# A change to a kernel

A Trainium2 kernel in raw Bass. Each change is traced through the code before it is run; then its result is given, and at the end why.

## The inputs

From the reference program:

~~~python
kernel_name = 'mk_flamingo_gated_d4_seqx_r8_b9ae39'
~~~

The reference program's inputs, by name, type and shape:

~~~text
x: float32 [8, 56, 128]
ctx_1024: float32 [8, 1500, 128]
mask_BxS2_ff1: float32 [8, 1500]
mask_BxS2_bk0: bool [8, 1500]
g_xattn: float32 [4]
g_ffn: float32 [4]
L0_xattn_wq: float32 [128, 128]
L0_xattn_wk: float32 [128, 128]
L0_xattn_wv: float32 [128, 128]
L0_xattn_ln_gamma: float32 [128]
L0_xattn_ln_beta: float32 [128]
L0_xattn_dense_w: float32 [128, 128]
L0_xattn_dense_b: float32 [128]
L0_ffn_w_gate: float32 [512, 128]
L0_ffn_w_up: float32 [512, 128]
L0_ffn_w_down: float32 [128, 512]
L1_xattn_q_w: float32 [128, 128]
L1_xattn_q_b: float32 [128]
L1_xattn_k_w: float32 [128, 128]
L1_xattn_k_b: float32 [128]
L1_xattn_v_w: float32 [128, 128]
L1_xattn_v_b: float32 [128]
L1_xattn_o_w: float32 [128, 128]
L1_xattn_o_b: float32 [128]
L1_ffn_router_w: float32 [16, 128]
L1_ffn_gate_up_w: float32 [16, 128, 256]
L1_ffn_down_w: float32 [16, 128, 128]
L1_ffn_shared_gate_w: float32 [256, 128]
L1_ffn_shared_up_w: float32 [256, 128]
L1_ffn_shared_down_w: float32 [128, 256]
L2_xattn_ln_x_w: float32 [128]
L2_xattn_ln_x_b: float32 [128]
L2_xattn_ln_l_w: float32 [128]
L2_xattn_ln_l_b: float32 [128]
L2_xattn_Wq: float32 [128, 512]
L2_xattn_Wkv: float32 [128, 1024]
L2_xattn_q_scale: float32 [64]
L2_xattn_k_scale: float32 [64]
L2_xattn_Wo: float32 [512, 128]
L2_xattn_ln_o_w: float32 [128]
L2_xattn_ln_o_b: float32 [128]
L2_ffn_w1: float32 [512, 128]
L2_ffn_b1: float32 [512]
L2_ffn_w2: float32 [128, 512]
L2_ffn_b2: float32 [128]
L2_ffn_gamma: float32 [128]
L2_ffn_beta: float32 [128]
L3_xattn_Wv: float32 [128, 128]
L3_xattn_Wk: float32 [128, 128]
L3_xattn_Wq: float32 [128, 128]
L3_xattn_Wo: float32 [128, 128]
L3_xattn_bo: float32 [128]
L3_ffn_gate_w: float32 [8, 128]
L3_ffn_gate_up_w: float32 [8, 1024, 128]
L3_ffn_down_w: float32 [8, 128, 512]
~~~

## The kernel

This version passes the check below. Parts that the changes do not touch are left out, as marked.

~~~python
from contextlib import ExitStack, contextmanager
import numpy as np
import concourse.bass as bass
from concourse import mybir
F32 = mybir.dt.float32
F16 = mybir.dt.float16
BF16 = mybir.dt.bfloat16
U8 = mybir.dt.uint8
ALU = mybir.AluOpType
ACT = mybir.ActivationFunctionType
AX = mybir.AxisListType
D = 128
B = 8
S = 56
N = B * S
NT = 4
TT = N // NT
# ... lines 18 to 103 left out
MAX_BANKS, TURN = (4, 5, 7), 24
MAX_AHEAD = 32
MAX_ORDER = [(0, u) for u in range(24)]
for _b in range(1, B):
    MAX_ORDER += [(_b, u) for u in range(4)] + [(_b - 1, TURN)] + [(_b, u) for u in range(4, 24)]
MAX_ORDER.append((B - 1, TURN))
# ... lines 110 to 114 left out
        self.eng, self.sem, self.n, self.turns = eng, sem, 0, None
# ... lines 116 to 125 left out
        before = self.n
# ... lines 127 to 133 left out
        self.eng, self.sem, self.n = eng, sem, 0
# ... lines 135 to 137 left out
def max_bank_of(b, u):
    return MAX_BANKS[MAX_ORDER.index((b, u)) % 3]
# ... lines 140 to 143 left out
def build(nc, io, out):
    ctx = ExitStack()
    with ctx:
        def sb(name, shape, dt=F32):
            return ctx.enter_context(nc.sbuf_tensor(name, shape, dt))[tuple(slice(0, n) for n in shape)]
        def sem(name):
            return ctx.enter_context(nc.semaphore(name))
        d_cln = nc.dram_tensor("d_cln", (B, KP, KT * D), F32).ap()
        d_clnT = nc.dram_tensor("d_clnT", (B, D, 2, C), F16).ap()
        d_k3 = nc.dram_tensor("d_k3", (B, 4, 4, 16, C), F16).ap()
# ... lines 154 to 156 left out
        d_latT = nc.dram_tensor("d_latT", (D, 2, N), F16).ap()
        d_rl = nc.dram_tensor("d_rl", (N, H8), F32).ap()
        ps = ctx.enter_context(nc.psum_tensor("ps", [128, 8, 512], F32))
        cst = sb("cst", [D, CST_N])
        sel = sb("sel", [D, 2, 4, D], F16)
# ... lines 162 to 165 left out
        tg = sb("tg", [D, 8])
# ... lines 167 to 177 left out
        w_k2h = sb("w_k2h", [D, 2, I2], F16)
# ... lines 179 to 187 left out
        gm4 = sb("gm4", [D, 4], F16)
# ... lines 189 to 196 left out
        def spread(name, rows=TT, n=NT):
            return vec[0:rows, V128.index(name), :].unsqueeze(1).broadcast_to([rows, n, D])
        ARENA = 35100
        arena = sb("arena", [D, ARENA])
        at = [0]
        def carve(shape, dt=F32):
            n = int(np.prod(shape[1:]))
            words = n if dt == F32 else (n + 1) // 2
            a = arena[0:shape[0], at[0]:at[0] + words]
            at[0] += words
            assert at[0] <= ARENA, at[0]
            if dt != F32:
                a = a.bitcast(dt)
            if len(shape) == 2:
                return a
            names = "abcd"[:len(shape) - 1]
            return a.rearrange("p (" + " ".join(names) + ") -> p " + " ".join(names),
                               **dict(zip(names[1:], shape[2:])))
        c_in = [carve([KP, KT, D]) for _ in range(2)]
        clnT1 = carve([D, 2, C], F16)
        clnT = [carve([D, 2, C], F16), clnT1]
        at[0] = 6144
# ... lines 219 to 226 left out
        at[0] = CTX_TOP
        cln = [carve([KP, KT, D]) for _ in range(2)]
        at[0] = LATE_AT
        late_k3 = [carve([D, 2, 500], F16) for _ in range(SETS)]
        late_v = [carve([KP, 4 * D]) for _ in range(SETS)]
        late_k = [carve([D, 500]) for _ in range(2)]
        at[0] = SQK_AT
        sqk = carve([KP, SQ, I2])
        at[0] = 32520
        wraw = carve([D, 5, FF])
        at[0] = 0
# ... lines 238 to 259 left out
        exs = [carve([D, N]) for _ in range(2)]
        core_end = at[0]
        at[0] = big2_at
        psum2 = [carve([KP, N]) for _ in range(2)]
        rden = carve([D, N])
        at[0] = core_end
        kvs = carve([D, B, D + 16])
        kvt = carve([D, B, D])
        ktmp_at = at[0]
        at0 = carve([S, B, D])
        rd0 = carve([S, B, 16])
        at[0] += NT * D
        c56T = carve([D, N])
        k1T = carve([D, N])
        q1T = carve([D, N + 8])
        v1 = carve([D, B, 8, 2, HD16 + 1])
        w_l1 = carve([D, 4, D])
        w_col1 = carve([D, 2])
        kblk = [carve([D, 2, 16, SP]) for _ in range(2)]
        at[0] = 28586
        m1 = carve([D, 2, 16])
        o1 = carve([D, D])
        w_r1 = carve([D, 16])
        sm16 = carve([TT, 8, NT, 16])
        wts = carve([TT, NT, E1])
        l1_end = at[0]
        ktmp = arena[:, ktmp_at:ktmp_at + B * D].rearrange("p (b n) -> p b n", b=B)
        at[0] = core_end
        sc1 = [carve([D, 16, SP]) for _ in range(2)]
        pr1 = [carve([D, 16, SP]) for _ in range(2)]
        pT1 = arena[:, big2_at - NT * FF:big2_at - NT * FF + 8 * D].rearrange("p (h n) -> p h n", h=8)
        at[0] = core_end
        clnT_s = [carve([D, 2, CL], F16) for _ in range(2)]
        cln_s = [carve([KP, KT + 1, D]) for _ in range(2)]
        qtT = carve([D, 2, H8, N], F16)
        latT = carve([D, 2, N], F16)
        ctxT = carve([D, H8, N])
        qT2 = ctxT
        sscl = [carve([KP, N]) for _ in range(2)]
        pexp = [carve([KP, N]) for _ in range(2)]
        rnl = carve([S, B, H8])
        at[0] = max(at[0], l1_end)
        m2 = carve([D, H8, D])
        w_kT2 = carve([D, 4, D])
        w_vT2 = carve([D, 4, D])
        w_o2 = carve([D, 4, D])
        w_q2 = carve([D, I2])
        qk_col = carve([D, 2])
        at[0] = core_end
        kst = [carve([D, 4, C], F16) for _ in range(3)]
        v3s = [carve([KP, KT, 192]) for _ in range(2)]
        q3 = arena[:, big_at:big_at + 2 * N].bitcast(F16).rearrange("p (g n) -> p g n", g=4)
        v3c = [arena[0:KP, big2_at + KT * D * p:big2_at + KT * D * p + KT * D].rearrange("p (j d) -> p j d", j=KT) for p in range(2)]
        q_hi = carve([D, N], F16)
        q_lo = carve([D, N], F16)
        qst3 = carve([D, B, 4, 4, S], F16)
        p3 = [carve([KP, 16, S]) for _ in range(2)]
        o3 = carve([D, B, 4, S])
        mx3 = [carve([TT, 2, 4, 3]) for _ in range(2)]
# ... lines 319 to 324 stand in the diff
        xTh = carve([D, 2, N], F16)
        q_z = wex[0][0:TT, 0:FF].rearrange("p (t d) -> p t d", t=NT)
        q_y = wex[0][0:TT, FF:2 * FF].rearrange("p (t d) -> p t d", t=NT)
        q_xT = wex[1][:, N:2 * N]
        qT0 = arena[:, 28762:28762 + N]
        q_st = wex[1][0:TT, 2 * N:2 * N + 24].rearrange("p (t n) -> p t n", t=NT)
        q_mv = wex[1][0:TT, 2 * N + 24:2 * N + 32].rearrange("p (t n) -> p t n", t=NT)
        q_ve, q_rs, q_nb, q_half = (wex[1][0:TT, 2 * N + 32 + 4 * k:2 * N + 36 + 4 * k] for k in range(4))
        ld_c = [sem(f"context_loaded{i}") for i in range(2)]
        ld_q = sem("queries_loaded")
        q_rows, q_act, q_pe, q_pool = sem("query_norms"), sem("queries_act"), sem("queries_pe"), sem("queries_pool")
        ld_t = [sem(f"turned_context_loaded{i}") for i in range(2)]
        ld_a = [sem(f"first_weights_loaded{i}") for i in range(3)]
        ld_w = sem("weights_loaded")
        a_ready = sem("first_weights_ready")
        st = [sem(f"context_results_stored{i}") for i in range(2)]
        a_full, a_free = sem("act_banks_full"), sem("act_banks_free")
        d_full, d_free = sem("dve_banks_full"), sem("dve_banks_free")
        wsum_in, wsum = sem("weight_sums_ready"), sem("weight_sums_summed")
        w_ready = sem("weights_ready")
        lk_full, lk_taken = sem("later_keys_full"), sem("later_keys_taken")
        lv_full, lv_taken = sem("later_values_full"), sem("later_values_taken")
        l_lo = sem("later_keys_remainders")
        h_used = sem("first_hidden_banks_used")
        ld_x = [sem(f"later_context_loaded{k}") for k in range(4)]
        st_l = [sem(f"later_results_stored{i}") for i in range(SETS)]
        c_var, c_sd = sem("context_variance"), sem("context_deviation")
        l0_var, l0_sd = sem("l0_variance"), sem("l0_deviation")
        l0_kn, l0_kaff = sem("l0_keys_normalised"), sem("l0_keys_affine")
        l0_w, l0_rhs = sem("l0_value_weights"), sem("l0_rhs_ready")
        l0_kp = sem("l0_kprime_ready")
        k_hi_ready, cln_hi = sem("l3_k_hi_ready"), sem("context_hi_ready")
        qt_hi = sem("l2_queries_hi_ready")
        sq_used = sem("l2_squares_used")
        acc_full, acc_used = sem("kv_sums_full"), sem("kv_sums_used")
        rn_sq, rn_sd = sem("l2_key_squares"), sem("l2_key_norms")
        dve_s, pool_s = sem("dve_steps"), sem("pool_steps")
        pe_passed = sem("tensor_waits_passed")
        operand, product = sem("operand_ready"), sem("product_ready")
        to_act, from_act = sem("act_input_ready"), sem("act_output_ready")
        ln_var, ln_rstd = sem("variance_ready"), sem("rstd_ready")
        ctx_done = sem("context_pass_done")
        h_in = [sem(f"hidden_products{m}") for m in range(2)]
        h_rows, h_turned, h_cols = sem("hidden_tile_ready"), sem("hidden_tile_turned"), sem("hidden_tile_copied")
        l0_att = sem("l0_attention_ready")
        l0_blk, l0_kv, l0_num = sem("l0_block_weights"), sem("l0_joined_sums"), sem("l0_numerators")
        l0_st, l0_ld = sem("l0_attention_stored"), sem("l0_attention_loaded")
        l1_ld, l1_zero = sem("l1_loaded"), sem("l1_padding_set")
        l1_kv, l1_ak = sem("l1_keys_values_products"), sem("l1_keys_values_copied")
        l1_k, l1_sr = sem("l1_keys_ready"), sem("l1_scores_read")
        l1_kq, l1_s, l1_m = sem("l1_key_blocks"), sem("l1_scores"), sem("l1_shifted")
        l1_p, l1_t, l1_pt = sem("l1_probs"), sem("l1_probs_transposed"), sem("l1_probsT_ready")
        l1_o, l1_on, l1_ot = sem("l1_out"), sem("l1_out_normalised"), sem("l1_out_transposed")
        l1_done = sem("l1_pair_done")
        ex_ld = [sem(f"expert_loaded{i}") for i in range(2)]
        ex_ldd = [sem(f"expert_down_loaded{i}") for i in range(2)]
        ex_hi, ex_split = sem("expert_weights_hi_ready"), sem("expert_weights_split")
        ex_gu, ex_act, ex_h = sem("expert_gate_up"), sem("expert_activated"), sem("expert_hidden")
        ex_dn, ex_w, ex_acc = sem("expert_down"), sem("expert_weighted"), sem("expert_added")
        ld_m = sem("layer_weights_loaded")
        st_m = sem("latents_stored")
        l2_ld = [sem(f"l2_loaded{i}") for i in range(2)]
        l2_s, l2_sc, l2_p, l2_pv = sem("l2_sim"), sem("l2_scaled"), sem("l2_probs"), sem("l2_pv_tile")
        l2_m = sem("l2_joined_matrices")
        ld_rn = sem("latent_key_norms_loaded")
        l2_zero = sem("l2_queries_zeroed")
        l2_kn = sem("l2_latent_key_norms")
        l2_acc, l2_den = sem("l2_probs_added"), sem("l2_denominators")
        l2_done = sem("l2_batch_done")
        l3_ld = [[sem(f"l3_keys_loaded{i}_{u}") for u in range(2)] for i in range(3)]
# ... lines 395 to 400 stand in the diff
        l3_dg, l3_sh, l3_row = sem("l3_maxima_ready"), sem("l3_maxima_turned"), sem("l3_shift_rows_ready")
        l3_s0 = sem("l3_sim_upper_heads")
        l3_s, l3_p, l3_pv, l3_o = sem("l3_sim"), sem("l3_probs"), sem("l3_pv_tile"), sem("l3_out_copied")
        l3_done = sem("l3_attention_done")
        st_out = sem("out_stored")
        lat_ready, l3_free, out_ready = sem("latents_ready"), sem("l2_memory_free"), sem("out_ready")
        def query_masks(eng, b, src):
            eng.tensor_tensor(qst3[:, b:b + 1].rearrange("p o g h q -> p (o g) h q"),
                              src.unsqueeze(2).broadcast_to([D, 4, 4, S]),
                              gm4.unsqueeze(1).unsqueeze(3).broadcast_to([D, 4, 4, S]), ALU.mult).then_inc(l3_q, 1)
        block = ctx.enter_context(nc.Block())
        def batch(t, b):
            names = "abcd"[:len(t.shape) - 2]
            return t[bass.ds(b, 1)].rearrange("o p " + " ".join(names) + " -> (o p) " + " ".join(names))
        k3_in = d_k3.rearrange("n g e (d s) c -> n (g e d) s c", s=2)
        def later_context(u):
            at = 500 * ((u - 12) % 3)
            return wex[(u - 12) // 3][:, at:at + 500] if u < 18 else arena[:, SQK_AT + 500 * (u - 18):][:, 0:500]
        def keys_taken(u):
            return (a_free, 3 + a_uses(u) + 7) if u < B else (lk_taken, u - B + 1)
        def values_taken(u):
            return (a_free, 3 + a_uses(u) + 8) if u < B else (lv_taken, u - B + 1)
        @block.sync
        def _(sp):
            def load_context(b, p):
                src = io["ctx"][bass.ds(b, 1)].rearrange("o (p j) d -> (o p) j d", j=KT)
                sp.dma_start(c_in[p][0:112], src[0:112]).then_inc(ld_c[p], 16)
                sp.dma_start(c_in[p][112:KP], src[112:KP]).then_inc(ld_c[p], 16)
            def load_turned(b, p):
                sp.dma_start(cT[p].rearrange("p j n -> p (j n)"), batch(io["ctxT"], b)).then_inc(ld_t[p], 16)
            n_first = 4
            first = [[(ident, io["cst"][:, 0:D]),
                      (vec[:, 0:n_first, :], io["vec"][0:n_first].unsqueeze(0).broadcast_to([D, n_first, D]))],
                     [(w_k3, io["L3_wkT"]), (w_l0[:, 0, :], io["L0_wk"]), (w_l0[:, 1, :], io["L0_wv"])],
                     [(w_v3, io["L3_wvT"]), (em, io["mask"].rearrange("b (p j) -> p b j", j=KT)), (w_k2, io["L2_wk"])]]
            for k, loads in enumerate(first):
                for dst, src in loads:
                    sp.dma_start(dst, src).then_inc(ld_a[k], 16)
                if k == 0:
                    sp.dma_start(x, io["x"].rearrange("(t p) d -> p t d", p=TT)).then_inc(ld_q, 16)
                    load_turned(0, 0)
                    sp.dma_start(w_q0, io["L0_wq"]).then_inc(ld_q, 16)
                    load_context(0, 0)
            load_context(1, 1)
            load_turned(1, 1)
            rest = [(wraw, io["wquant"]), (cst[:, D:CST_N], io["cst"][:, D:CST_N]),
                    (vec[:, n_first:, :], io["vec"][n_first:].unsqueeze(0)
                     .broadcast_to([D, len(V128) - n_first, D])),
                    (sel, io["sel"]), (kmask, io["kmask"].rearrange("b (p j) -> p b j", j=KT)),
                    (w_d0, io["L0_wd"]), (w_r3, io["L3_router"]), (w_q3, io["L3_wqT"]),
                    (w_o3, io["L3_woT"]), (qks, io["qks"].unsqueeze(0).broadcast_to([D, 2, HD8])),
                    (b1v, io["b1"].unsqueeze(0).broadcast_to([D, FF])),
                    (gates, io["gates"].unsqueeze(0).broadcast_to([D, 8]))]
            def store_results(b, p, more=True):
                sp.wait_ge(d_free, 6 * b + 3 + 3)
                sp.dma_start(batch(d_cln, b), cln[p].rearrange("p j d -> p (j d)")).then_inc(st[p], 16)
# ... lines 457 to 546 left out
            def load_keys3(b, p, part):
                cols = (slice(0, 500), slice(500, C))[part]
# ... lines 549 to 598 left out
        def _(pe):
# ... lines 600 to 752 left out
            for r in range(2):
                pe.matmul(ps[SP * r:SP * r + S, 2, :], cs("mean", 1)[:, 0:S],
                          head_parity(vec[0:1, V128.index("L1_vb"), :], r).unsqueeze(1).broadcast_to([1, B, 8, HD16]),
# ... lines 756 to 933 left out
            def pv2(b, p, t):
                rows = KP if t < KT else S
                if t == 0:
                    pe.wait_ge(l2_done, b + 1)
                pe.wait_ge(l2_p, (KT + 1) * b + t + 3)
                pe.matmul(ps[0:D, 4 + 2 * p, 0:N], cln_s[p][0:rows, t, :], pexp[(t + p) % 2][0:rows],
                          start=(t == 0), stop=(t == KT)).then_inc(l2_pv, 1)
            def denominators2(b, p):
                pe.wait_ge(l2_acc, (KT + 1) * (b + 1) + 2)
                pe.matmul(ps[0:D, 5 + 2 * p, 0:N], cs("mean", KP), psum2[p], start=True, stop=True).then_inc(l2_den, 1)
            def batch2(b, p, loads, first=False, more=True):
                for t in range(KT + 1):
                    if t + 2 <= KT:
                        sim2(b, p, t + 2)
                    elif more:
                        if t + 2 == KT + 1:
                            pe.wait_ge(l2_ld[1 - p], 80 * loads)
                        sim2(b + 1, 1 - p, t + 1 - KT)
                    pv2(b, p, t)
                    if t == 1 and not first:
                        denominators2(b - 1, 1 - p)
            pe.wait_ge(l2_ld[0], 80)
            sim2(0, 0, 0)
            sim2(0, 0, 1)
            batch2(0, 0, 1, first=True)
            batch2(1, 1, 2)
            with pe.Fori(1, B // 2 - 1) as i:
                for p in range(2):
                    batch2(2 * i + p, p, i + 1 + p)
            batch2(B - 2, 0, B // 2)
            batch2(B - 1, 1, None, more=False)
            denominators2(B - 1, 1)
            for t in range(NT):
                pe.wait_ge(l2_done, 2 * t + 4)
                for h in range(H8):
                    mm = pe.matmul(ps[0:TT, 0, D * t:D * t + D], ctxT[:, h, TT * t:TT * t + TT], m2[:, h, :],
                                   start=(h == 0), stop=(h == H8 - 1))
            mm.then_inc(product, 1)
            keep_clock(48, 7)
            pe.wait_ge(w_ready, 2)
            quantised_ffn(1, 3, 1, 4)
            keep_clock(23, 7)
            op.next()
            transposes(z, 0)
            keep_clock(3, 7)
            op.next()
            pe.matmul(ps[0:D, 1, 0:N], w_q3[:, :], xT, start=True, stop=True).then_inc(product, 1)
            keep_clock(6, 7)
            op.next()
            for g in range(4):
                pe.matmul(ps[0:D, g, 0:N], sel[:, 0, g, :], q_hi, start=True, stop=False)
                mm = pe.matmul(ps[0:D, g, 0:N], sel[:, 1, g, :], q_lo, start=False, stop=True)
            mm.then_inc(product, 1)
            def max_bank(bn, u):
                at = MAX_ORDER.index((bn, u))
# ... lines 989 to 995 stand in the diff
            def max_sim(bn, u):
                third, g, r = u // 8, u % 8 // 2, u % 2
                if u == 0:
                    pe.wait_ge(l3_q, bn + 1)
                if u in (0, 8):
                    pe.wait_ge(l3_ld[bn % 3][third], 128 * (bn // 3 + 1))
                q = qst3[64 * r:64 * r + 64, bn:bn + 1, g, 2 * r:2 * r + 2, :]
                pe.matmul(ps[0:TT, max_bank(bn, u), 0:500], q.rearrange("p o h q -> p (o h q)"),
                          kst[bn % 3][64 * r:64 * r + 64, g, 500 * third:500 * third + 500],
                          start=True, stop=True).then_inc(l3_mx[r], 1)
            def turn_maxima(bn):
                pe.wait_ge(l3_dg, bn + 1)
                pe.transpose(ps[0:D, max_bank(bn, TURN), 0:TT], m3.rearrange("p r n -> p (r n)"), ident[0:TT, 0:TT])\
                    .then_inc(l3_sh, 1)
            def sim3(b, t):
                pe.wait_ge(l3_p, KT * b + t + 1)
                if t == 0:
                    pe.wait_ge(l3_row, 2 * (b + 1))
                for g in range(4):
                    for r in range(2):
                        rows = slice(64 * r, 64 * r + 64)
                        mm = pe.matmul(ps[0:KP, 2 * (t % 2) + r, 112 * g:112 * g + 112],
                                       kst[b % 3][rows, g, KP * t:KP * t + KP],
                                       qst3[rows, b:b + 1, g, 2 * r:2 * r + 2, :].rearrange("p o h q -> p (o h q)"),
                                       start=True, stop=True)
                        if r == 0 and g == 3:
                            mm.then_inc(l3_s0, 1)
                mm.then_inc(l3_s, 1)
            def pv3(b, p, t):
                pe.wait_ge(l3_p, KT * b + t + 3)
                for g in range(4):
                    pe.matmul(ps[32 * g:32 * g + 32, 6, 0:168], v3s[p][:, t, 32 * g:32 * g + 32],
                              p3[t % 2][:, 3 * g:3 * g + 3, :].rearrange("p h q -> p (h q)"),
                              start=(t == 0), stop=(t == KT - 1), skip_group_check=True)
                for g in range(4):
                    mm = pe.matmul(ps[32 * g:32 * g + 16, 6, 168:224], v3s[p][:, t, 128 + 16 * g:144 + 16 * g],
                                   p3[t % 2][:, 12 + g, :], start=False, stop=(t == KT - 1), skip_group_check=True)
                mm.then_inc(l3_pv, 1)
            def batch3(b, p):
                for t in range(KT):
                    if t + 1 < KT:
                        sim3(b, t + 1)
                    elif b + 1 < B:
                        sim3(b + 1, 0)
                    for n in range(2):
                        ahead = 2 * (KT * b + t) + MAX_AHEAD + n
                        if ahead < 24 * B:
                            max_sim(ahead // 24, ahead % 24)
                    if t == KT - 3 and b + 1 < B:
                        turn_maxima(b + 1)
                    if t == 0:
                        pe.wait_ge(l3_v, b + 1)
                        pe.wait_ge(l3_o, b + 1)
                    pv3(b, p, t)
            pe.wait_ge(l3_pad, 12 * 16)
# ... lines 1051 to 1107 left out
        def _(act):
# ... lines 1109 to 1117 left out
            def take_later(u, k, keys, values):
# ... lines 1119 to 1124 left out
                act.copy(late_k3[h][:, 0, :], ps[0:D, k[0], 0:500])
                act.copy(late_k[u % 2], ps[0:D, k[0], 0:500]).then_inc(keys_taken(u)[0], 1)
                act.wait_ge(*values)
                act.copy(late_v[h], ps[0:KP, k[1], :]).then_inc(values_taken(u)[0], 1)
# ... lines 1129 to 1136 left out
            def context(b, p, loads, first=False, more=True):
                if first:
# ... lines 1139 to 1146 left out
                    act.copy(q_xT, ps[0:D, 6, 0:N]).then_inc(q_act, 1)
# ... lines 1148 to 1154 left out
                for u in range(6):
# ... lines 1156 to 1159 left out
                    act.copy(kraw[:, 2 * u:2 * u + 2, :], src[:, :, 0, :]).then_inc(a_free, 1)
# ... lines 1161 to 1166 left out
                if first:
                    act.wait_ge(q_pe, 3)
                    act.copy(qT0, ps[0:D, 6, 0:N]).then_inc(q_act, 1)
# ... lines 1170 to 1172 left out
                for u in range(3):
                    act.wait_ge(d_full, 6 * b + 3 + u + 1)
                    act.copy(clnT[p][:, 0, 500 * u:500 * u + 500], ps[0:D, 3 + u, 0:500]).then_inc(cln_hi, 1)
# ... lines 1176 to 1181 left out
            act.activation(tg[:, :], gates[:, :], ACT.Tanh).then_inc(from_act, 1)
# ... lines 1183 to 1196 left out
            for r in range(2):
                act.wait_ge(l1_kv, 3 + r)
                rows = slice(SP * r, SP * r + S)
                act.copy(v1[rows, :, :, r, 0:HD16], ps[rows, 2, :].rearrange("p (b h d) -> p b h d", b=B, h=8))\
                    .then_inc(l1_ak, 1)
            later(10, 11, 12)
            act.activation(qss[0:1, 2, 0:1], tg[0:1, 0:1], ACT.Silu)
# ... lines 1204 to 1212 left out
            act.activation(qss[0:1, 2, 0:1], tg[0:1, 0:1], ACT.Exp)
            def heads_joined1(i):
                act.wait_ge(l1_ot, i + 1)
                act.copy(xT2[:, 2 * i * S:2 * (i + 1) * S].rearrange("p (e s) -> p e s", e=2),
                         ps[0:D, 7, 0:D].rearrange("p (e s) -> p e s", e=2)[:, :, 0:S]).then_inc(l1_done, 1)
            def probs1(i):
# ... lines 1219 to 1221 left out
                act.activation(pr1[i % 2], sc1[i % 2], ACT.Exp).then_inc(l1_p, 1)
# ... lines 1223 to 1225 left out
            for i in range(NT):
                if i + 1 < NT:
                    probs1(i + 1)
                if i < 2:
                    later(22 + i)
                act.wait_ge(l1_t, i + 1)
                if i:
                    act.wait_ge(l1_o, i)
                act.copy(pT1.rearrange("p (k h) n -> p k (h n)", k=2), ps[0:D, 2 + 2 * (i % 2):4 + 2 * (i % 2), :])\
                    .then_inc(l1_pt, 1)
                if i > 1:
                    heads_joined1(i - 2)
            heads_joined1(NT - 2)
            heads_joined1(NT - 1)
            act.wait_ge(l2_m, 1)
            act.copy(m2.rearrange("p (c r) n -> p r c n", r=2),
                     ps[0:D, 6:8, :].rearrange("p r (c n) -> p r c n", c=4)).then_inc(l2_m, 1)
            def silu1(e, p):
                act.wait_ge(ex_gu, e + 1)
                act.activation(exs[p], ps[0:D, 2 + 2 * p, 0:N], ACT.Silu).then_inc(ex_act, 1)
            silu1(0, 0)
            silu1(1, 1)
            act.wait_ge(to_act, 1)
            act.activation(sm16[:, 6], sm16[:, 0], ACT.Sigmoid).then_inc(from_act, 1)
            with act.Fori(1, E1 // 2) as i:
                for p in range(2):
                    silu1(2 * i + p, p)
            for t in range(NT):
                act.wait_ge(product, PRODUCT["latent_q"] + t)
                act.activation(big2[:, t, :], ps[0:TT, t, :], ACT.Square).then_inc(from_act, 1)
            act.wait_ge(to_act, 2)
            act.activation(qss[:, 2, :], qss[:, 0, :], ACT.Sqrt).then_inc(from_act, 1)
            act.wait_ge(product, PRODUCT["latent_k"])
            for t in range(NT):
                act.activation(big3[:, t, :], ps[0:TT, 4 + t, :], ACT.Square).then_inc(from_act, 1)
            act.wait_ge(product, PRODUCT["latent_qT"])
            act.wait_ge(l2_zero, 1)
            act.copy(qT2[64:D, 1::2, :], ps[64:D, 0:4, 0:N]).then_inc(from_act, 1)
            act.wait_ge(to_act, 3)
            act.activation(qss[:, 1, :], qss[:, 1, :], ACT.Sqrt).then_inc(from_act, 1)
            for half in range(2):
                act.wait_ge(product, PRODUCT["queries2"] + half)
                for h in range(4 * half, 4 * half + 4):
                    act.copy(qtT[:, 0, h, :], ps[0:D, (4 + h) % 8, 0:N]).then_inc(qt_hi, 1)
            with act.Fori(0, B // 2) as i:
                for p in range(2):
                    b = 2 * i + p
                    for t in range(KT + 1):
                        n = (KT + 1) * b + t
                        rows = KP if t < KT else S
                        act.wait_ge(l2_sc, n + 3)
                        act.wait_ge(l2_pv, n + 1)
                        act.wait_ge(l2_acc, n + 1)
                        bias = kbias[:, bass.ds(b, 1), t] if t < KT else lbias[0:S, :]
                        act.activation(pexp[(t + p) % 2][0:rows], sscl[(t + p) % 2][0:rows], ACT.Exp, bias=bias)\
                            .then_inc(l2_p, 1)
            for t in range(NT):
                act.wait_ge(to_act, 4 + t)
                act.activation(big2[:, t, :], big[:, t, :], ACT.Gelu).then_inc(from_act, 1)
# ... lines 1285 to 1300 stand in the diff
                    act.wait_ge(l3_s0, n + 1)
                    act.wait_ge(l3_s, n + 1)
                    act.wait_ge(l3_pv, n + 1)
                    act.activation(p3[t % 2].rearrange("p (k h) q -> p k (h q)", k=2),
                                   ps[0:KP, 2 * (t % 2):2 * (t % 2) + 2, 0:8 * S], ACT.Exp).then_inc(l3_p, 1)
# ... lines 1306 to 1312 stand in the diff
            act.copy(wh3[0][:, 0, :], wex[0][:, 0:2 * FF]).then_inc(ex_hi, 1)
            def split_hi3(e, p, loads):
                act.wait_ge(ex_ld[p], 16 * (E1 // G1 // 2) + 16 * loads)
                if not isinstance(e, int) or e > 1:
                    act.wait_ge(ex_gu, E1 + 4 * (e - 1))
                act.copy(wh3[p][:, 0, :], wex[p][:, 0:2 * FF]).then_inc(ex_hi, 1)
            def gelu3(e, p, loads, more=True):
                for c in range(4):
                    act.wait_ge(ex_gu, E1 + 4 * e + c + 1)
                    act.activation(exs[c % 2], ps[0:D, 2 + 2 * (c % 2), 0:N], ACT.Gelu).then_inc(ex_act, 1)
                    if c == 0 and more:
                        split_hi3(e + 1, 1 - p, loads)
            gelu3(0, 0, 1)
            act.wait_ge(to_act, 8)
            act.activation(sm8[:, 0], sm8[:, 7], ACT.Exp).then_inc(from_act, 1)
            gelu3(1, 1, 2)
            with act.Fori(1, E3 // 2 - 1) as i:
                for p in range(2):
                    gelu3(2 * i + p, p, i + 1 + p)
            gelu3(E3 - 2, 0, E3 // 2)
            gelu3(E3 - 1, 1, None, more=False)
        @block.gpsimd
        def _(pool):
            for p in range(2):
                pool.nop().then_inc(st[p], 32)
            pool.nop().then_inc(ex_acc, 2)
            ch = Chain(pool, pool_s)
            rs = [0]
            def rsqrt_of(out, var, power):
                rs[0] += 1
                pool.wait_ge(ln_var, rs[0])
                pool.tensor_tensor(out, var, power, ALU.pow).then_inc(ln_rstd, 1)
            pool.wait_ge(ld_a[0], A_LOADS[0] * 16)
            for _ in range(2):
                rsqrt_of(q_rs, q_ve, q_half)
            pool.wait_ge(q_act, 3)
            gain, bias = (vec[0:TT, V128.index(n), :].unsqueeze(1).broadcast_to([TT, NT, D]) for n in ("L0_g", "L0_b"))
            ch.link(pool.tensor_tensor(q_y, q_y, gain, ALU.mult))
            ch.link(pool.tensor_tensor(q_y, q_y, bias, ALU.add))
            pool.tensor_scalar(q_y, q_y, 0.0, 1e-6, ALU.max, ALU.add).then_inc(q_pool, 1)
            pool.wait_ge(ld_a[2], A_LOADS[2] * 16)
            def remainders(*units):
                for u in units:
                    k3 = late_k3[u % SETS]
                    pool.wait_ge(*keys_taken(u))
                    pool.tensor_tensor(k3[:, 1, :], late_k[u % 2], k3[:, 0, :], ALU.subtract).then_inc(l_lo, 1)
            for b in range(B):
                p = b % 2
                pool.wait_ge(acc_full, b + 1)
                if b == 0:
                    pool.wait_ge(l0_var, 1)
                ch.step(pool.tensor_copy(rhs0[:, :, D:D + 1], em[:, b, :].unsqueeze(2)))
                ch.step(pool.tensor_copy(rhs0[:, :, D + 1:D + 2], em2[:, b, :].unsqueeze(2)))
                if b < B - 1:
                    remainders(b)
                pool.wait_ge(l0_w, b + 1)
                pool.tensor_tensor(rhs0[:, :, 0:D], c_in[p], sm[:, 11, 0:KT].unsqueeze(2)
                                   .broadcast_to([KP, KT, D]), ALU.mult).then_inc(l0_rhs, 1)
# ... lines 1371 to 1390 left out
            def key_blocks(i):
                for e in range(2):
                    at = (2 * i + e) * S
                    ins = pool.tensor_tensor(kblk[i % 2][:, e, :, 0:S], k1T[:, at:at + S].unsqueeze(1)
                                             .broadcast_to([D, 16, S]), cs("hmask").unsqueeze(2)
                                             .broadcast_to([D, 16, S]), ALU.mult)
                    if e == 0:
                        ch.link(ins)
                ins.then_inc(l1_kq, 1)
            pool.wait_ge(l1_k, 1)
            key_blocks(0)
            key_blocks(1)
            rsqrt()
            rsqrt()
            remainders(10, 11, 12, 13, 14)
            rsqrt()
            remainders(15, 16, 17, 18, 19)
            for i in range(2, NT):
                pool.wait_ge(l1_s, i - 1)
                key_blocks(i)
                remainders(18 + i)
            remainders(22, 23)
            def add_expert(e, p):
                pool.wait_ge(ex_w, e + 3)
                pool.tensor_tensor(y2, y2, big[:, :, D * p:D * p + D], ALU.add).then_inc(ex_acc, 1)
            rsqrt()
            ch.link(pool.memset(y2, 0.0))
            for e in range(E1 - 1):
                pool.wait_ge(ex_acc, e + 2)
                add_expert(e, e % 2)
            rsqrt()
            pool.memset(qT2, 0.0).then_inc(l2_zero, 1)
            with pool.Fori(0, B // 2) as i:
                for p in range(2):
                    b = 2 * i + p
                    for t in range(KT + 1):
                        n = (KT + 1) * b + t
                        rows = KP if t < KT else S
                        pool.wait_ge(l2_p, n + 3)
                        if t == 0:
                            pool.wait_ge(l2_den, b + 1)
                            ins = pool.tensor_tensor(psum2[p], pexp[(t + p) % 2],
                                                     cs("mean", KP)[:, 0:1].broadcast_to([KP, N]), ALU.mult)
                        else:
                            pool.wait_ge(l2_acc, n + 2)
                            ins = pool.tensor_tensor(psum2[p][0:rows], psum2[p][0:rows], pexp[(t + p) % 2][0:rows],
                                                     ALU.add)
                        ins.then_inc(l2_acc, 1)
            rsqrt()
            rsqrt()
            for p in range(2):
                ch.link(pool.memset(v3s[p], 0.0))
                ch.step(pool.memset(v3s[p][:, :, 0:D].rearrange("p j (g c) -> p j g c", c=32)[:, :, :, 24:25], 1.0))
                ch.step(pool.memset(v3s[p][:, :, D:].rearrange("p j (g c) -> p j g c", c=16)[:, :, :, HD16:HD16 + 1], 1.0))
            ch.sync()
            rsqrt()
            def spread_values3(b):
                p = b % 2
                pool.wait_ge(l3_ldv[p], 32 * (b // 2 + 1))
                if b > 1:
                    pool.wait_ge(l3_pv, KT * (b - 1) + 2)
                ch.step(pool.tensor_copy(v3s[p][:, :, 0:D].rearrange("p j (g c) -> p j g c", c=32)[:, :, :, 0:24],
                                         v3c[p][:, :, 0:96].rearrange("p j (g c) -> p j g c", c=24)))
# ... lines 1454 to 1467 stand in the diff
                pool.wait_ge(ex_acc, e + 2)
                add_expert(e, e % 2)
        @block.vector
        def _(dve):
            ch = Chain(dve, dve_s)
            product_in, act_in = Count(dve, product), Count(dve, from_act)
            rstd_in = Count(dve, ln_rstd)
            def tt(out, a, b, op):
                return dve.tensor_tensor(out, a, b, op)
            def over(col, shape):
                return col.unsqueeze(2).broadcast_to(shape)
            def signal(s, after=None):
                ch.sync()
                if after:
                    dve.wait_ge(operand, after)
                dve.nop().then_inc(s, 1)
            def layernorm(src, dst, eps, gain=None, bias=None, twice=False):
                for t in range(NT):
                    ch.step(dve.bn_stats(lnst[:, t, :], src[:, t, :]))
                ch.sync()
                for t in range(NT):
                    ch.step(dve.bn_aggr(lnmv[:, t, :], lnst[:, t, :]))
                ch.sync()
                if twice:
                    dve.tensor_scalar(lnve, lnmv[:, :, 1], 1.0 + eps, eps * eps, ALU.mult, ALU.add).then_inc(ln_var, 1)
                else:
                    dve.tensor_scalar(lnve, lnmv[:, :, 1], eps, None, ALU.add).then_inc(ln_var, 1)
                if gain:
                    for t in range(NT):
                        ch.step(dve.scalar_tensor_tensor(dst[:, t, :], src[:, t, :], lnmv[:, t, 0:1],
                                                         spread(gain)[:, t, :], ALU.subtract, ALU.mult))
                    ch.sync()
                rstd_in.next()
                for t in range(NT):
                    if gain:
                        ch.step(dve.scalar_tensor_tensor(dst[:, t, :], dst[:, t, :], lnrs[:, t:t + 1],
                                                         spread(bias)[:, t, :], ALU.mult, ALU.add))
                    else:
                        ch.step(dve.tensor_scalar(dst[:, t, :], src[:, t, :], lnmv[:, t, 0:1], lnrs[:, t:t + 1],
                                                  ALU.subtract, ALU.mult))
                ch.sync()
            def residual(k, src):
                ch.link(dve.scalar_tensor_tensor(x[:, :, :], src, tg[0:TT, k:k + 1], x[:, :, :],
                                                 ALU.mult, ALU.add))
            def turned(dst, k):
                product_in.next()
                dve.tensor_copy(dst, ps[0:D, k, 0:N]).then_inc(operand, 1)
            def quantise(src, tmp, dst, scales, ffn=None):
                if ffn == 1:
                    for t in range(NT):
                        act_in.next()
                        ch.step(dve.tensor_reduce(acol[:, 0, t:t + 1], src[:, t, :], AX.X, ALU.max,
                                                  apply_absolute_value=True))
                    ch.sync()
                elif ffn is None:
# ... lines 1523 to 1618 left out
            def context(b, p, loads, first=False, more=True):
# ... lines 1620 to 1641 left out
                for half in range(1 if more else 2):
                    n_units = 6 if more else 3
                    dve.wait_ge(a_free, a_uses(b) + 3 + n_units * (half + 1))
                    some = slice(2 * n_units * half, 2 * n_units * (half + 1))
# ... lines 1646 to 1659 left out
                tt(kn, kraw, r[:, :, 0:1].broadcast_to([KP, KT, D]), ALU.mult).then_inc(l0_kn, 1)
# ... lines 1661 to 1703 left out
            ch.step(tt(ktmp, cs("blk").unsqueeze(1).broadcast_to([D, B, D]),
                       kv_all[:, :, D + 1:D + 2].broadcast_to([D, B, D]), ALU.mult))
            ch.step(tt(kvs[:, :, D:D + 16], cs("hmask").unsqueeze(1).broadcast_to([D, B, 16]),
                       kv_all[:, :, D:D + 1].broadcast_to([D, B, 16]), ALU.mult))
            ch.sync()
            product_in.next()
            for k in range(2):
                some = slice(4 * k, 4 * k + 4)
                ch.link(tt(kvs[:, some, 0:D], ps[0:D, 2 + k, :].rearrange("p (b n) -> p b n", b=4),
                           w_q0.unsqueeze(1).broadcast_to([D, 4, D]), ALU.mult))
# ... lines 1714 to 1717 left out
            rounded_weights(slice(0, 3))
            for k in range(3):
# ... lines 1720 to 1725 left out
                ins = tt(at0[:, 3 * k:3 * k + n].rearrange("p b (h e) -> p b h e", e=8),
                         src[:, :, 0:D].rearrange("p b (h e) -> p b h e", e=8),
                         r.unsqueeze(3).broadcast_to([S, n, 16, 8]), ALU.mult)
            ins.then_inc(l0_att, 1)
            quantised_weights(slice(0, 3))
# ... lines 1731 to 1788 left out
            def shift1(i):
# ... lines 1790 to 1793 left out
                tt(sc.rearrange("p (k h) s -> p k h s", k=2), ps[:, 0:2, :]
                   .rearrange("p k (h s) -> p k h s", h=8),
                   cs("causal").unsqueeze(1).unsqueeze(1).broadcast_to([D, 2, 8, SP]), ALU.add).then_inc(l1_sr, 1)
# ... lines 1797 to 1799 left out
            def normalise1(i):
# ... lines 1801 to 1804 left out
                for e in range(2):
                    rows = slice(64 * e, 64 * e + 64)
                    ch.step(dve.reciprocal(m1[rows, 1, :].rearrange("p (h r) -> p h r", r=2), outs[rows, e, :, :, HD16]))
                ch.sync()
                for e in range(2):
                    rows = slice(64 * e, 64 * e + 64)
                    r1 = m1[rows, 1, :].rearrange("p (h r) -> p h r", r=2)
                    ins = tt(o1[rows].rearrange("p (h r d) -> p h r d", h=8, r=2), outs[rows, e, :, :, 0:HD16],
                             r1.unsqueeze(3).broadcast_to([64, 8, 2, HD16]), ALU.mult)
# ... lines 1814 to 1828 left out
            def pick(v, n, k, low):
                rank = cs("rank", TT)[:, 0:n].unsqueeze(1).broadcast_to([TT, NT, n])
# ... lines 1831 to 1845 left out
            def hidden1(e, p):
                dve.wait_ge(ex_act, e + 1)
                tt((xT2, xT3)[p], ps[0:D, 3 + 2 * p, 0:N], exs[p], ALU.mult).then_inc(ex_h, 1)
            def weigh(e, p, weight, first):
                dve.wait_ge(ex_dn, first + e + 1)
                dve.wait_ge(ex_acc, first + e + 1)
                tt(big[:, :, D * p:D * p + D], ps[0:TT, 6 + p, :].rearrange("p (t n) -> p t n", t=NT),
                   weight.broadcast_to([TT, NT, D]), ALU.mult).then_inc(ex_w, 1)
# ... lines 1854 to 1940 left out
            def batch2(b, p, first=False):
                for t in range(KT + 1):
# ... lines 1943 to 1947 left out
                    if first and t == 6:
                        rounded_weights(slice(3, 5))
                    if first and t == 8:
                        quantised_weights(slice(3, 5))
# ... lines 1952 to 1989 left out
            query_masks(dve, 0, ps[0:D, 0:4, 0:S])
            def maximum(bn, u):
                dve.wait_ge(l3_mx[u % 2], 12 * bn + u // 2 + 1)
                dve.tensor_reduce(mx3[bn % 2][:, u % 2, u % 8 // 2, u // 8:u // 8 + 1],
                                  ps[0:TT, max_bank_of(bn, u), 0:500], AX.X, ALU.max).then_inc(l3_mxd, 1)
# ... lines 1995 to 2028 left out
            def expert3(e, p, first=False, more=True, between=None):
                for c in range(4):
                    dve.wait_ge(ex_act, E1 + 4 * e + c + 1)
                    tt(h3[p][:, c, :], ps[0:D, 3 + 2 * (c % 2), 0:N], exs[c % 2], ALU.mult).then_inc(ex_h, 1)
# ... lines 2033 to 2119 left out
~~~

## The check

Each version is built for the chip and then run in the instruction-level simulator with its race detector on. The run must end, and the outputs must be finite and agree with the reference within bounds. A version can fail by a data race, a semaphore race, a deadlock, NaN or inf, wrong values, a read of memory that it has not written, or a refusal by the build. The simulator fills memory that was never written with NaN and refuses most reads of bytes that still belong to an earlier tile.

## Change 1, to the kernel above

~~~diff
--- before.py
+++ after.py
@@ -319,6 +319,7 @@
         m3 = carve([TT, 2, 64])
         sm8 = carve([TT, 8, NT, 8])
         wt3 = carve([TT, NT, 8])
+        turned3 = carve([68, TT], F16)
         at[0] = core_end
         h3 = [carve([D, 4, N]) for _ in range(2)]
         wh3 = [carve([D, 2, 2 * FF], F16) for _ in range(2)]
@@ -395,6 +396,7 @@
         l3_ldv = [sem(f"l3_values_loaded{i}") for i in range(2)]
         l3_pad = sem("l3_pad_loaded")
         l3_v = sem("l3_values_spread")
+        l3_tn = sem("l3_turned_maxima_copied")
         l3_q = sem("l3_queries_ready")
         l3_mx = [sem(f"l3_max_sim{r}") for r in range(2)]
         l3_mxd = sem("l3_max_done")
@@ -989,7 +991,7 @@
                 if at >= 3:
                     b_was, u_was = MAX_ORDER[at - 3]
                     if u_was == TURN:
-                        pe.wait_ge(l3_row, 2 * (b_was + 1))
+                        pe.wait_ge(l3_tn, b_was + 1)
                     else:
                         pe.wait_ge(l3_mxd, 24 * b_was + u_was + 1)
                 return MAX_BANKS[at % 3]
@@ -1285,16 +1287,15 @@
             act.wait_ge(product, PRODUCT["queries3T"])
             act.wait_ge(l3_q, 1)
             act.copy(q3, ps[0:D, 0:4, 0:N]).then_inc(l3_free, 1)
-            def shift_rows3(b):
+            def copy_maxima3(b):
                 act.wait_ge(l3_sh, b + 1)
-                for r, heads in ((0, slice(0, 2)), (64, slice(2, 4))):
-                    act.copy(qst3[r:r + 4, b:b + 1, :, heads, :].rearrange("p o g h q -> p (o g) (h q)"),
-                             ps[r:r + 4, max_bank_of(b, TURN), 0:TT].unsqueeze(1).broadcast_to([4, 4, TT]))\
-                        .then_inc(l3_row, 1)
+                if b:
+                    act.wait_ge(l3_row, 2 * b)
+                act.copy(turned3, ps[0:68, max_bank_of(b, TURN), 0:TT]).then_inc(l3_tn, 1)
             def outputs3(b):
                 act.wait_ge(l3_pv, KT * (b + 1) + 2)
                 act.copy(o3[:, b].rearrange("p h q -> p (h q)"), ps[0:D, 6, 0:224]).then_inc(l3_o, 1)
-            shift_rows3(0)
+            copy_maxima3(0)
             for b in range(B):
                 for t in range(KT):
                     n = KT * b + t
@@ -1306,7 +1307,7 @@
                     if t == 0 and b:
                         outputs3(b - 1)
                     if t == KT - 3 and b + 1 < B:
-                        shift_rows3(b + 1)
+                        copy_maxima3(b + 1)
             outputs3(B - 1)
             act.wait_ge(l3_done, 1)
             act.wait_ge(ex_ld[0], 16 * (E1 // G1 // 2) + 16)
@@ -1454,14 +1455,25 @@
                 ch.link(pool.tensor_copy(v3s[p][:, :, D:].rearrange("p j (g c) -> p j g c", c=16)[:, :, :, 0:HD16],
                                          v3c[p][:, :, 96:D].rearrange("p j (g c) -> p j g c", c=HD16)))
                 pool.nop().then_inc(l3_v, 1)
+            def shift_rows3(b):
+                pool.wait_ge(l3_tn, b + 1)
+                for r, heads in ((0, slice(0, 2)), (64, slice(2, 4))):
+                    pool.tensor_copy(qst3[r:r + 4, b:b + 1, :, heads, :].rearrange("p o g h q -> p (o g) (h q)"),
+                                     turned3[r:r + 4].unsqueeze(1).broadcast_to([4, 4, TT])).then_inc(l3_row, 1)
             pool.wait_ge(l3_free, 2)
             pool.wait_ge(l3_q, 1)
+            for b in range(1, 4):
+                query_masks(pool, b, q3[:, :, S * b:S * b + S])
+            shift_rows3(0)
+            spread_values3(0)
+            query_masks(pool, 4, q3[:, :, 4 * S:5 * S])
+            spread_values3(1)
+            for b in range(5, B):
+                query_masks(pool, b, q3[:, :, S * b:S * b + S])
             for b in range(1, B):
-                query_masks(pool, b, q3[:, :, S * b:S * b + S])
-                if b < 3:
-                    spread_values3(b - 1)
-            for b in range(2, B):
-                spread_values3(b)
+                shift_rows3(b)
+                if b + 1 < B:
+                    spread_values3(b + 1)
             rsqrt()
             ch.link(pool.memset(y2, 0.0))
             for e in range(E1, E1 + E3 - 1):
~~~

### Trace

1. The diff, hunk by hunk.
- Arena: new `turned3 = carve([68, TT], F16)` after `wt3`; TT = 448 // 4 = 112, so 56 words on partitions 0-67.
- New semaphore `l3_tn`.
- TensorE `max_bank`: reuse of a TURN bank waits on `l3_tn >= b_was + 1` instead of `l3_row >= 2 * (b_was + 1)`; banks 4, 5, 7.
- ScalarE: `shift_rows3` becomes `copy_maxima3`, one copy PSUM to `turned3`, incrementing `l3_tn`; it adds a wait `l3_row >= 2 * b`.
- The two call sites are renamed.
- GpSimd: new `shift_rows3` copies `turned3` into `qst3` rows 0-3 and 64-67, incrementing `l3_row`; `query_masks`, `shift_rows3` and `spread_values3` are reordered.

2. Does `turned3` fit and overlap anything live? Layer 3 carve from `core_end` in words: `kst` 3 × 3000 (C = 1500 from three thirds of 500) = 9000; `v3s` 2 × 12 × 192 = 4608 (KT = 12, KP = 125); `q_hi`, `q_lo` 448; `qst3` 3584; `p3` 1792; `o3` 1792; `mx3` 48; `m3` 128; `sm8` 256; `wt3` 32; `turned3` 56. Sum 21744. The layer 1 carve from `core_end` through `kblk` is 1152 + 1024 + 1024 + 128 + 512 + 448 + 448 + 456 + 2176 + 512 + 2 + 2 × 32 × SP (4096 at SP = 64) = 11978 and precedes `at[0] = 28586`; so `core_end` can be at most about 16600 if these do not overlap, and its value is left out. The passing code needs `core_end + 21688 <= 35100`; the margin for 56 more cannot be formed. `at[0] = core_end` follows directly, so no later address moves. Layer 2 tenants of those words finish before `product` reaches `queries3T`, which ScalarE waits on before `copy_maxima3(0)`.

3. Are operands legal? The ScalarE copy reads PSUM `ps[0:68, ...]` and writes F16 SBUF from partition 0. GpSimd reads only SBUF `turned3`, which satisfies the Trainium skill's "PSUM — Partial Sum Buffer" rule that GpSimd has no PSUM access. Starts are partitions 0 and 64, same in source and destination. Rounding fp32 to F16 happens once, in the ScalarE copy, and the F16 to F16 copy is exact, so `qst3` receives the same bits as before.

4. Are partitions 0-67 of the bank written? `pe.transpose(ps[0:D, max_bank(bn, TURN), 0:TT], m3 ...)` writes all 128 partitions, then `l3_sh`. The copy now also reads partitions 4-63, which come from `m3[:, 0, 4:64]`. The transpose reads all of `m3` already; the lines filling it are left out. Those extra rows of `turned3` are never read by GpSimd, which takes `[0:4]` and `[64:68]`.

5. `turned3` is one buffer. Write b: after `l3_sh >= b + 1` and `l3_row >= 2b`. Read b: after `pool.wait_ge(l3_tn, b + 1)`, each copy adding 1 to `l3_row`. b = 0: write, `l3_tn` = 1, reads bring `l3_row` to 2. b = 1: write waits for 2, both reads of batch 0 complete. b = 7: waits for 14. `l3_row` cannot pass 2b before write b, because shift b needs `l3_tn >= b + 1`. Each wait value is met by one set of increments only.

6. PSUM bank reuse. The TURN bank's only reader is now the ScalarE copy, and `l3_tn` is attached to that copy. MAX_ORDER: (0, TURN) sits at 28, bank 5; position 31 = (1, 6) waits on `l3_tn >= 1`. The wait guards exactly the read it must.

7. Did the removed `l3_row` wait also guard `qst3`? `max_sim(bn, u)` reads `qst3` of batch bn rows 64r..64r+63, including the shift rows; shift bn overwrites those. Chain: max_sim(bn) → `l3_mx` → `maximum` → `l3_dg` → transpose → `l3_sh` → `l3_tn` → GpSimd write. The transpose follows every max_sim of bn in TensorE order: for b = 0, ahead = 2t + 32 + n reaches (1, 23) at t = 7, and `turn_maxima(1)` comes at t = 9. The write by `query_masks(bn)` is ordered through `l3_q >= bn + 1` in max_sim at u = 0, and so through the same chain. `sim3` keeps `pe.wait_ge(l3_row, 2 * (b + 1))` at t = 0. Both sides of the GpSimd write are held.

8. Deadlock, GpSimd order: masks 1-3, shift 0, spread 0, mask 4, spread 1, masks 5-7, shift 1, spread 2, shift 2, ... shift 7.
- Shift 0 needs turn 0, which precedes (1, 4) and needs masks 0 and 1 only; mask 1 is issued earlier. The TensorE prologue is left out, but MAX_AHEAD = 32 means positions up to (1, 7), needing `l3_q >= 2` and `l3_tn >= 1`, the latter from ScalarE without GpSimd.
- Spread 0 needs only `l3_ldv[0]`; `pv3(0, 0)` waits `l3_v >= 1`, met after shift 0.
- Shift 1 needs turn 1 at batch 0, t = 9, which needs spread 0 and masks up to 2 (ahead 48 at t = 8). ScalarE `copy_maxima3(1)` at t = 9 needs `l3_row >= 2`, already met.
- Spread 2 waits `l3_pv >= 14`, all twelve pv3 of batch 0 over the initial 2. `pv3(0, 11)` follows `sim3(1, 0)`, which needs `l3_row >= 4`; shift 1 is issued before spread 2, so this resolves. The opposite order would have closed a cycle.
- Shift b+1 needs turn at batch b, t = 9, after `l3_v >= b + 1` from spread b, issued earlier. Middle trip: shift 4 follows spread 4, which needs batch 2 finished, needing shift 3, issued before. Last: shift 7 after spread 7; `sim3(7, 0)` needs 16 = 8 × 2.
- TensorE waits on `l3_tn` at (bn+1, 6): for bn = 1, ahead 54 at t = 11; ScalarE copies after its exp at t = 9, needing only sim3(0, 9) and the turn.
No cycle forms.

9. Neighbours on GpSimd. `spread_values3` ends with `ch.link` before the nop, unchanged, and the counts of `l3_v` and `l3_q` stay in batch order: 0..7 and 1..7. The shift copies touch neither `v3s` nor other batches' `qst3`; the two copies write disjoint partitions and heads. Mask 4 reads `q3`, guarded by `l3_free >= 2` earlier. The Trainium skill's "GPSIMD Engine Reference" warns that consecutive Pool instructions are no barrier; the only same-byte pair, mask b and shift b, is ordered by semaphores per step 7.

10. Weighing. Counts match, the bank guard sits on the true reader, and the order is free of cycles. The riskiest new access is ScalarE overwriting the single `turned3` while GpSimd still reads it, closed by `act.wait_ge(l3_row, 2 * b)`. Residual risks are the arena margin and the contents of `m3` columns 4-63, both decided in omitted lines. The forecast is a pass.

Verdict before the run: it passes the check (chance of passing: 80 in 100).

### Result

The version failed with a data race.

~~~text
RaceCondition: Serialization hazard (Pool instruction with Q7 core 4 reading SBUF partitions 64-79 then Pool instruction with Q7 core 0 reading SBUF partitions 64-79): the earlier instruction is Pool instruction #227 and engine Pool is only synchronized with Pool instructions through #225 when the current instruction issues; two Q7 cores both reading, or both writing, the same 16 SBUF partitions at the same time can corrupt data and hang the Pool engine (seen on trn2 hardware). Make the Pool engine wait for the earlier instruction's completion before it issues the current one.
Earlier instruction:
I-7679 :  PL TensorTensor out=[dt.float16@arena_set+55824:[[70200, 128], [1, 896]]] in=[dt.float16@arena_set+5928:[[70200, 128], [448, 4], [0, 4], [1, 56]], dt.float16@gm4_set:[[4, 128], [0, 4], [1, 4], [0, 56]]] op=AluOpType.mult  update:S[l3_queries_ready]++1
Current instruction:
I-7682 :  PL TensorCopy out=[dt.float16@arena_set+4546048:[[70200, 4], [224, 4], [1, 112]]] in=[dt.float16@arena_set+4561200:[[70200, 4], [0, 4], [1, 112]]]  update:S[l3_shift_rows_ready]++1
~~~

## Trying a fix

Pool can read partitions 64-79 through two cores at once. The earlier instruction writes at 55824. The current one, the `r = 64` copy, starts at 4546048 = 64 * 70200 + 53248; less 112 for head 2, `qst3` begins at 53136, and 55824 is three batches of 896 beyond, so #227 is mask 3. Its core 4 serves partitions 64-79; the four-row copy starts at 64, so core 0 does. The `l3_tn` chain covers mask 1 only (#225). Moving `shift_rows3` to Pool set this off; step 9 compared bytes, not cores. A repair can wait for all issued masks before the copies, and for the copies before mask 4 or any spread, which use core 4 there again. Both waits fit in `shift_rows3`: `l3_q` at 4, later B, and `l3_row`.

~~~diff
--- before.py
+++ after.py
@@ -1457,8 +1457,10 @@
                 pool.nop().then_inc(l3_v, 1)
             def shift_rows3(b):
+                pool.wait_ge(l3_q, B if b else 4)
                 pool.wait_ge(l3_tn, b + 1)
                 for r, heads in ((0, slice(0, 2)), (64, slice(2, 4))):
                     pool.tensor_copy(qst3[r:r + 4, b:b + 1, :, heads, :].rearrange("p o g h q -> p (o g) (h q)"),
                                      turned3[r:r + 4].unsqueeze(1).broadcast_to([4, 4, TT])).then_inc(l3_row, 1)
+                pool.wait_ge(l3_row, 2 * (b + 1))
             pool.wait_ge(l3_free, 2)
             pool.wait_ge(l3_q, 1)
~~~

Before shift 0, `l3_q` is 1 from Vector plus masks 1-3, so 4; before later shifts it is 8. `l3_row` reaches 2 * (b + 1) by the two copies just issued. Both waits count work already issued ahead of them, so no cycle is added, and later increments follow the waits. The two copies share core 0 on different partitions. The remaining risk is a second fault in omitted lines that the first one hid. Chance of passing: 87 in 100.

The patched version passed the check.

The run confirms that the two waits together satisfy the check; neither was tested alone, and the patched version was not run on a chip. They cure the fault by waiting for completion on both sides of the copies, and keep the copies on GpSimd. They give up overlap with neighbouring masks and spreads. "The `l3_tn` chain covers mask 1 only" is likely, since it rests partly on left-out VectorE lines.

## Why change 1 failed

The deciding rule comes from the message: two Q7 cores must not both read, or both write, the same 16 partitions unsynchronized, whatever the bytes. Before change 1 ScalarE made these copies, so no few-partition GpSimd copy stood beside the masks. On trn2 such an overlap has been seen to corrupt data and hang the engine; whether the cores meet depends on timing, and this version was not run on a chip.

The trace in hindsight. Step 9 visited the neighbours, cited the warning that consecutive Pool instructions are no barrier, and closed with "the only same-byte pair, mask b and shift b, is ordered". It did not ask which core serves partitions 64-67 in the copy. Step 3 noted "Starts are partitions 0 and 64" and tested those starts only for legality.

Step 8 itself recorded that shift 0 depends on "masks 0 and 1 only", so masks 2 and 3 could still be running. Step 10 was wrong to call the `turned3` overwrite the riskiest new access and to leave only the arena margin and `m3` as residual risks. The patched version passed with both of those unchanged.

Step 8 also said that ScalarE's copy after its exp at t = 9 was "needing only sim3(0, 9) and the turn". That exp waits for `l3_pv` at 10 as well, which is eight `pv3` over the initial 2, and the copy waits for `l3_row` at 2. Both come earlier in the order, so no cycle follows.

Step 2 miscounted `v1` as 2176 words. The slice `96:D` in four groups gives HD16 = 8, so `v1` is 128 × 9 = 1152 and the sum is 10954, which moves the bound on `core_end` from about 16600 to 28586 − 10954 = 17632. The message places `turned3` at 68400 / 2 = 34200 words, ending at 34256 of 35100.

To carry over. When a compute instruction is added or moved on GpSimd, work out from the start partition of each operand which Q7 core serves which 16 partitions. Where a neighbouring GpSimd instruction, before or after, reaches the same 16 through another core, and both read or both write them, check that the later one waits for the completion of the earlier one. Disjoint bytes do not close the question.
